# A change to a kernel

A Trainium2 kernel in raw Bass. Each change is traced through the code before it is run; then its result is given, and at the end why.

## The inputs

From the reference program:

~~~python
kernel_name = 'mk_audio_tower_d1_tok_audfeat2048_r4_5bfe39'
~~~

The reference program's inputs, by name, type and shape:

~~~text
x: float32 [64, 750, 1]
L0_tok_W: float32 [512, 128]
L0_tok_b: float32 [512]
L0_attn_Wq: float32 [512, 512]
L0_attn_Wk: float32 [512, 128]
L0_attn_Wv: float32 [512, 128]
L0_attn_Wo: float32 [512, 512]
L0_ffn_gate_w: float32 [8, 512]
L0_ffn_gate_bias: float32 [8]
L0_ffn_shared_gw: float32 [1408, 512]
L0_ffn_shared_dw: float32 [512, 704]
L0_ffn_up_w: float32 [8, 704, 512]
L0_ffn_down_w: float32 [8, 512, 352]
~~~

## The kernel

This version passes the check below. Parts that the changes do not touch are left out, as marked.

~~~python
from contextlib import ExitStack
import numpy as np
import concourse.bass as bass
from concourse import mybir
from concourse.alu_op_type import AluOpType as ALU
F32 = mybir.dt.float32
F32R = mybir.dt.float32r
BF16 = mybir.dt.bfloat16
I32 = mybir.dt.int32
U32 = mybir.dt.uint32
ACT = mybir.ActivationFunctionType
AX = mybir.AxisListType
P = 128
BATCH, SEQ = 64, 750
PATCH, STRIDE = 128, 64
NPOS = (SEQ - PATCH) // STRIDE + 1
TOK = BATCH * NPOS
D = 512
KC = D // P
TT = TOK // P
NKV, NGRP, HD = 4, 4, 32
THETA = 10000.0
QK = (NKV * NGRP + NKV) * HD
QKV = QK + NKV * HD
EPS = 1e-5
GB = 3
GQ = GB * NPOS
GK = 32
NG = -(-BATCH // GB)
TG = 4
AT = -(-NG // TG)
AG = [min(TG, NG - TG * a) for a in range(AT)]
TOKP = NG * GQ + GK
QROWS = NGRP * GQ
NEG = -1e30
E = 8
H = 352
SH = 2
HC = [P, P, H - 2 * P]
UPW = KC * 2 * H
WA = UPW + 2 * D
SLOT = UPW + 3 * D
NSLOT = SH + E
NB = (2 * TOK + E * (P - 1)) // P
EARLY = 3
J0 = SH * EARLY
LATE = SH * (TT - EARLY)
TMIN = 2 * TOK // P
FIRST_FRONT = 4
EARLY_SLOT = 8
PLACES = [4, 5, 6, 7, 8, 9, 2, 3]
WRAP = 6
HI_BITS = -4096
WCH = [2 * H] * KC + [D] * 3
W_SPLITS = [0, 1, 2, 2] + [0, 0, 1, 1, 2, 2] + [3]
assert sum(W_SPLITS) == SH * len(WCH)
C_ID, C_TRI, C_ONE, C_MASK = 0, P, 2 * P, 3 * P
C_REV = C_MASK + GK
C_THR = C_REV + E
C_BLK = C_THR + TT
C_HEAD = C_BLK + NB + 1
C_ROPE = C_HEAD + NKV
C_END = C_ROPE + TT * 2 * HD
def build(nc, xT, tok_w, tok_b, consts, wqkv, wo, gate_w, gate_b, wa, wb, out):
    x_disp = nc.dram_tensor("x_disp", [(NB + 1) * P, D], F32, kind="Internal").ap()
    y_disp = nc.dram_tensor("y_disp", [NB * P, D], F32, kind="Internal").ap()
    out_rows = out.rearrange("b n d -> (b n) d")
    ctx = ExitStack()
    with ctx:
        def sb(name, shape, dt=F32):
            return ctx.enter_context(nc.sbuf_tensor(name, shape, dt))
        def sem(name):
            return ctx.enter_context(nc.semaphore(name))
        AUX = 2 * WCH[0] + 3 * P
        with ExitStack() as first:
            split = [first.enter_context(nc.sbuf_tensor(f"split{s}", [P, SLOT], F32R)) for s in range(NSLOT)]
            split.append(first.enter_context(nc.sbuf_tensor("split_aux", [P, AUX], F32R)))
# ... lines 78 to 80 left out
        def f32(o, n, rows=P):
            for t, start in ((aux, NSLOT * SLOT), (expert_w, SH * SLOT), (shared_w, 0)):
                if o >= start:
                    return t[0:rows, o - start:o - start + n]
        def parts(o, n, rows=P):
            s = min(o // SLOT, NSLOT)
            return split[s][0:rows, o - s * SLOT:o - s * SLOT + n]
        wtmp_at = NSLOT * SLOT
        wtmp = [f32(wtmp_at + u * WCH[0], WCH[0]) for u in range(2)]
# ... lines 90 to 110 left out
        wtop = sb("wtop", [P, 2, TT])
# ... lines 112 to 114 left out
        ps = ctx.enter_context(nc.psum_tensor("ps", [P, 8, 512], F32))
# ... lines 116 to 119 left out
        thr = cst[:, C_THR:C_THR + TT]
        blki = cst[:, C_BLK:C_BLK + NB + 1]
        headm = cst[:, C_HEAD:C_HEAD + NKV]
        at = [FIRST_FRONT * SLOT]
        def front(n):
            at[0] += n
            return f32(at[0] - n, n)
        wqkv_sb = front(KC * QKV).rearrange("p (k n) -> p k n", k=KC)
        wo_sb = front(NGRP * D).rearrange("p (g n) -> p g n", g=NGRP)
        xnT = front(KC * TOKP).rearrange("p (k t) -> p k t", k=KC)
        yT = xnT
        QT = front(NGRP * TOKP)
        KT = front(TOKP)
        VT = front(TOKP)
        PT = [front(TG * QROWS) for _ in range(2)]
        KD, VD, VB = ([front(TG * P) for _ in range(2)] for _ in range(3))
        assert at[0] <= EARLY_SLOT * SLOT
        at[0] = EARLY_SLOT * SLOT
        praw = front(NPOS * BATCH)
        pT = front(TOK)
        ropeA, ropeB = praw, pT
        tokw = front(D)
        tokb = front(D)
        rope = front(TT * 2 * HD).rearrange("p (i c d) -> p i c d", i=TT, c=2)
        qkv = [front(QKV) for _ in range(2)]
        assert at[0] <= (NSLOT - 1) * SLOT
        at[0] = (NSLOT - 1) * SLOT
        xn = front(TT * D).rearrange("p (i d) -> p i d", i=TT)
        prob_at = at[0]
        prob = [front(TG * P) for _ in range(2)]
        assert at[0] <= NSLOT * SLOT
        at[0] = prob_at
        def routing(n):
            return front(n)
        sc, sbias, t0, t1, sel1, sel2, msel, pos = (routing(TT * E) for _ in range(8))
        m1, m2, r1, r2, wsum = (routing(TT) for _ in range(5))
# ... lines 156 to 163 left out
        def x_at(i):
            if i < EARLY:
                return EARLY_SLOT * SLOT + i * 2 * D
            return wtmp_at if i == EARLY else EARLY_SLOT * SLOT
        def xh(i):
            return parts(x_at(i), D).rearrange("p (k t) -> p k t", k=KC)
        def xl(i):
            return parts(x_at(i) + D, D).rearrange("p (k t) -> p k t", k=KC)
# ... lines 172 to 175 left out
        def tmp(late, n):
            return (xb if late else yb)[:, 0:n]
        lo_early, lo_late = (2, 3), (4, 5)
        def wchunk(s, n, view):
            return view(s * SLOT + sum(WCH[:n]), WCH[n], HC[2] if n == len(WCH) - 1 else P)
        l_x, l_tokw, l_tokb, l_cst, l_rope = (sem(n) for n in ("l_x", "l_tokw", "l_tokb", "l_cst", "l_rope"))
        l_qkv, l_wo, l_gate = sem("l_qkv"), sem("l_wo"), sem("l_gate")
        l_slot = [sem(f"l_slot{s}") for s in range(NSLOT)]
        l_again = sem("l_again")
        zeroed, scattered, xb_loaded = sem("zeroed"), sem("scattered"), sem("xb_loaded")
        experts_loaded = sem("experts_loaded")
        all_stored = sem("all_stored")
# ... lines 188 to 202 left out
        def pair(name):
            return [sem(name), sem("late_" + name)]
        g_done, u_done, hT_ps, y_done = pair("g_done"), pair("u_done"), pair("hT_ps"), pair("y_done")
        silu_done, hT_ready = pair("silu_done"), pair("hT_ready")
        h_done, y_used = pair("h_done"), pair("y_used")
        htmp_ready, hl_ready = pair("htmp_ready"), pair("hl_ready")
        wtmp_ready, wl_ready, xtmp_ready, xl_ready = (sem(n) for n in ("wtmp_ready", "wl_ready", "xtmp_ready", "xl_ready"))
        wh_ready, xh_ready = sem("wh_ready"), sem("xh_ready")
        two_through = sem("two_through")
        late_wl_ready = sem("late_wl_ready")
        def proj_bank(i):
            return (4, 6, 0)[i % 3]
        def tiles_of(a):
            return min(TT, -(-(TG * (a + 1) * GQ + GK) // P))
        def up(s, k, half):
            return parts(s * SLOT + (2 * k + half) * H, H)
        def down(s, c):
            return parts(s * SLOT + UPW + c * D, D, HC[c])
        block = ctx.enter_context(nc.Block())
        @block.sync
        def _(sp):
            sp.dma_start(praw.rearrange("p (n b) -> p n b", n=NPOS),
                         bass.AP(xT.tensor, 0, [[BATCH, P], [STRIDE * BATCH, NPOS], [1, BATCH]])).then_inc(l_x, 16)
            sp.dma_start(tokb, bass.AP(tok_b.tensor, 0, [[0, P], [1, D]])).then_inc(l_tokb, 16)
            sp.dma_start(wqkv_sb, wqkv).then_inc(l_qkv, 16)
            sp.dma_start(gw[:], gate_w).then_inc(l_gate, 16)
            sp.dma_start(gb[:], bass.AP(gate_b.tensor, 0, [[0, P], [1, E]])).then_inc(l_gate, 16)
            def load_slot(s, w):
                sp.dma_start(f32(s * SLOT, WA), wa[w]).then_inc(l_slot[s], 16)
                sp.dma_start(f32(s * SLOT + WA, D, HC[2]), wb[w]).then_inc(l_slot[s], 16)
            def load_experts(first, last):
                for e in range(first, last):
                    load_slot(PLACES[e], SH + e)
            load_slot(0, 0)
            sp.dma_start(wo_sb, wo).then_inc(l_wo, 16)
            load_slot(1, 1)
            sp.wait_ge(zero_ready, 1)
            sp.dma_start(x_disp.rearrange("(b p) d -> p b d", p=P),
                         bass.AP(xb, 0, [[D, P], [0, NB + 1], [1, D]])).then_inc(zeroed, 16)
            sp.dma_start(y_disp[TMIN * P:, :].rearrange("(b p) d -> p b d", p=P),
                         bass.AP(xb, 0, [[D, P], [0, NB - TMIN], [1, D]])).then_inc(zeroed, 16)
            sp.wait_ge(wo_done, TT)
            load_experts(0, PLACES.index(EARLY_SLOT))
            sp.wait_ge(scattered, 2 * TT * 16)
            sp.wait_ge(blk_ready, 1)
            sp.dma_start(xb[:], x_disp[0:P, :]).then_inc(xb_loaded, 16)
            sp.wait_ge(u_done[0], J0)
            load_experts(PLACES.index(EARLY_SLOT), WRAP)
            last_b = sp.value_load(trip[0:1, 0:1], min_val=TMIN - 1, max_val=NB - 1)
            def load_x(b):
                sp.wait_ge(xbT_ps, b)
                sp.dma_start(xb[:], x_disp[bass.ds(b * P, P), :]).then_inc(xb_loaded, 16)
            def store_y(b):
                sp.wait_ge(y_used[0], b + (EARLY + 1))
                sp.dma_start(y_disp[bass.ds(b * P, P), :], yb[:]).then_inc(y_stored, 16)
            load_x(1)
            sp.wait_ge(y_done[0], EARLY)
            load_experts(WRAP, E)
            load_x(2)
# ... lines 262 to 265 left out
            store_y(last_b)
            sp.wait_ge(y_stored, last_b * 16 + 16)
            sp.sem_inc(all_stored, 1)
            for i in range(TT):
# ... lines 270 to 273 left out
        def _(pe):
            mm = nc.tensor.matmul
            def transposes(dst, srcs, ident_ap):
                for o, src in zip(dst, srcs):
                    last = nc.tensor.transpose(o, src, ident_ap)
                return last
# ... lines 280 to 285 left out
            def norm_T(i):
                pe.wait_ge(xn_ready, i + 1)
                pe.wait_ge(l_cst, 16)
                if i >= 2:
                    pe.wait_ge(xnT_ready, i - 1)
                b = 2 + i % 2
                transposes([ps[:, b, k * P:(k + 1) * P] for k in range(KC)],
                           [xn[:, i, k * P:(k + 1) * P] for k in range(KC)], ident).then_inc(xnT_ps, 1)
# ... lines 294 to 306 left out
            def rope_T(i):
                pe.wait_ge(qkr_ready, i + 1)
                pe.wait_ge(v_ready, i + 1)
                b = proj_bank(i)
                r = qkv[i % 2]
                transposes([ps[:, b + c // 4, (c % 4) * P:(c % 4 + 1) * P] for c in range(6)],
                           [r[:, c * P:(c + 1) * P] for c in range(6)], ident).then_inc(ropeT_ps, 1)
            def scores(a):
                n = AG[a] * P
                if a >= 2:
                    pe.wait_ge(sub_done, a - 1)
                mm(ps[0:QROWS, a % 2, 0:n], identb[0:QROWS, 0:QROWS],
                   maskb[0:QROWS, :].unsqueeze(1).to_broadcast([QROWS, AG[a] * NKV, GK]), start=True, stop=False)
                pe.wait_ge(kd_ready, a + 1)
                for j in range(AG[a]):
                    t = (TG * a + j) * GQ
                    last = mm(ps[0:QROWS, a % 2, j * P:(j + 1) * P], QT[:, t * NGRP:(t + GQ) * NGRP], KD[a % 2][:, j * P:(j + 1) * P],
                              start=False, stop=(j == AG[a] - 1))
                last.then_inc(s_done, 1)
            def value_blocks(a):
                pe.wait_ge(vd_ready, a + 1)
                if a >= 1:
                    pe.wait_ge(vb_ready, a)
                transposes([ps[:, 2, j * P:(j + 1) * P] for j in range(AG[a])],
                           [VD[a % 2][:, j * P:(j + 1) * P] for j in range(AG[a])], ident).then_inc(vB_ps, 1)
            def prob_T(a):
                pe.wait_ge(prob_ready, a + 1)
                if a >= 2:
                    pe.wait_ge(pT_ready, a - 1)
                transposes([ps[:, 4 + a % 2, j * QROWS:(j + 1) * QROWS] for j in range(AG[a])],
                           [prob[a % 2][0:QROWS, j * P:(j + 1) * P] for j in range(AG[a])],
                           ident[0:QROWS, 0:QROWS]).then_inc(pT_ps, 1)
            def prob_v(a):
                pe.wait_ge(pT_ready, a + 1)
                pe.wait_ge(vb_ready, a + 1)
                if a >= 1:
                    pe.wait_ge(yT_ready, a)
                for j in range(AG[a]):
                    c = slice(j * QROWS, (j + 1) * QROWS)
                    last = mm(ps[:, 6, c], VB[a % 2][:, j * P:(j + 1) * P], PT[a % 2][:, c], start=True, stop=True)
                last.then_inc(pv_done, 1)
            def out_proj(i):
                pe.wait_ge(yT_ready, min(i + 2, AT))
                pe.wait_ge(l_wo, 16)
                pe.wait_ge(resid_done, i) if i >= 1 else pe.wait_ge(xnT_ready, TT)
                for g in range(NGRP):
                    last = mm(ps[:, 3, :], yT[:, g, i * P:(i + 1) * P], wo_sb[:, g, :],
                              start=(g == 0), stop=(g == NGRP - 1))
                last.then_inc(wo_done, 1)
            def norm2_T(i):
                pe.wait_ge(xn2_ready, i + 1)
                if i >= 1:
                    pe.wait_ge(x2T_ready, i)
                transposes([ps[:, 7, k * P:(k + 1) * P] for k in range(KC)],
                           [xn[:, i, k * P:(k + 1) * P] for k in range(KC)], ident).then_inc(x2T_ps, 1)
# ... lines 362 to 391 left out
            def logits(i):
                if i == 0:
                    pe.wait_ge(l_gate, 32)
                    pe.wait_ge(yT_ready, AT)
                pe.wait_ge(x2T_ready, i + 1)
                for k in range(KC):
                    last = mm(ps[:, 6, i * E:(i + 1) * E], xn2T[:, k, i * P:(i + 1) * P], gw[:, k, :],
                              start=(k == 0), stop=(k == KC - 1))
                last.then_inc(logit_done, 1)
            def ranks():
                pe.wait_ge(sel_ready, 1)
                mm(ps[:, 7, 0:TT * E], tri, msel, start=True, stop=True)
                mm(ps[:, 7, TT * E:2 * TT * E], ones, msel, start=True, stop=True).then_inc(rank_done, 1)
            def gate_up(ph, half, xk, w):
                for k in range(KC):
                    last = mm(ps[:, half, 0:H], xk(k), w(k, half), start=(k == 0), stop=(k == KC - 1))
                last.then_inc((u_done if half else g_done)[ph], 1)
            def hidden_T(ph, j):
                for c in range(3):
                    last = nc.tensor.transpose(ps[:, 4, c * P:(c + 1) * P], hg[:, c * P:(c + 1) * P], ident)
                last.then_inc(hT_ps[ph], 1)
            def down_proj(ph, j, w):
                pe.wait_ge(hT_ready[ph], j + 1)
                for c in range(3):
                    last = mm(ps[:, 5, :], hT[0:HC[c], c, :], w(c), start=(c == 0), stop=(c == 2))
                last.then_inc(y_done[ph], 1)
            def block_T(b):
                pe.wait_ge(xb_loaded, (b + 1) * 16)
                transposes([ps[:, 7, k * P:(k + 1) * P] for k in range(KC)],
                           [xb[:, k * P:(k + 1) * P] for k in range(KC)], ident).then_inc(xbT_ps, 1)
            def split_product(o, x_hi, x_lo, w_hi, w_lo, first, final):
                mm(o, x_hi, w_hi, start=first, stop=False)
                mm(o, x_hi, w_lo, start=False, stop=False)
                return mm(o, x_lo, w_hi, start=False, stop=final)
            def shared_gate_up(ph, j, half):
                i, s = j // SH + EARLY * ph, j % SH
                lo = (lo_early, lo_late)[ph][s]
                if half == 0 and s == 0:
                    pe.wait_ge(xh_ready, i + 1)
                    pe.wait_ge(xl_ready, i + 1)
                for k in range(KC):
                    last = split_product(ps[:, half, 0:H], xh(i)[:, k, :], xl(i)[:, k, :], up(s, k, half),
                                         up(lo, k, half), k == 0, k == KC - 1)
                last.then_inc((u_done if half else g_done)[ph], 1)
            def shared_down(ph, j):
                s = j % SH
                lo = (lo_early, lo_late)[ph][s]
                if s == 0 and j > 0:
                    pe.wait_ge(y_used[ph], j // SH)
                pe.wait_ge(hl_ready[ph], j + 1)
                pe.wait_ge(hT_ready[ph], j + 1)
                for c in range(3):
                    t = slice(c * P, (c + 1) * P)
                    last = split_product(ps[:, 5, :], hh[0:HC[c], t], hl[0:HC[c], t], down(s, c),
                                         down(lo, c), s == 0 and c == 0, s == SH - 1 and c == 2)
                if s == SH - 1:
                    last.then_inc(y_done[ph], 1)
            pe.wait_ge(sub_done, AT)
            for j in range(J0):
                if j < SH:
                    pe.wait_ge(wh_ready, (j + 1) * len(WCH))
                if j > 0:
                    pe.wait_ge(h_done[0], j)
                shared_gate_up(0, j, 0)
                if j == 0:
                    logits(0)
                if j > 0:
                    hidden_T(0, j - 1)
                shared_gate_up(0, j, 1)
                if j == 0:
                    norm2_T(TT - 1)
                    logits(1)
                    logits(2)
                    pe.wait_ge(pT_ready, AT)
                if j == 1:
                    logits(3)
                    logits(4)
                if j > 0:
                    shared_down(0, j - 1)
                if j == 2:
                    ranks()
            def entry(table, b, n):
                return pe.value_load(table[0:1, b:b + 1] if isinstance(b, int) else table[0:1, bass.ds(b, 1)],
                                     min_val=0, max_val=n)
            def expert_up(s):
                return lambda k, half: expert_w[:, bass.ds(s * SLOT + (k * 2 * H + half * H), H)]
            def expert_down(s):
                return lambda c: expert_w[0:HC[c], bass.ds(s * SLOT + (UPW + c * D), D)]
            def expert_step(b, tail):
                e, w = entry(blk, b, E - 1), expert_up(entry(place, b, E - 1))
                pe.wait_ge(experts_loaded, e + 1)
                pe.wait_ge(xbT_ready, b + 1)
                pe.wait_ge(h_done[0], b + J0)
                gate_up(0, 0, lambda k: xbT[:, k, :], w)
                hidden_T(0, b + (J0 - 1))
                gate_up(0, 1, lambda k: xbT[:, k, :], w)
                block_T(b + 1)
                tail()
            def expert_tail(b):
                w = expert_down(entry(place, b, E - 1))
                pe.wait_ge(y_used[0], b + EARLY)
                down_proj(0, b + J0, w)
            pe.wait_ge(slot_ready, 1)
# ... lines 495 to 497 left out
            last_b = pe.value_load(trip[0:1, 0:1], min_val=TMIN - 1, max_val=NB - 1)
            with pe.Fori(1, last_b + 1) as b:
                expert_step(b, lambda: expert_tail(b - 1))
            pe.wait_ge(late_wl_ready, 4)
            for j in range(LATE):
                pe.wait_ge(h_done[0], last_b + (J0 + 1)) if j == 0 else pe.wait_ge(h_done[1], j)
                shared_gate_up(1, j, 0)
                hidden_T(0, last_b + J0) if j == 0 else hidden_T(1, j - 1)
                shared_gate_up(1, j, 1)
                if j == 0:
                    expert_tail(last_b)
                    pe.wait_ge(y_used[0], last_b + (EARLY + 1))
                else:
                    shared_down(1, j - 1)
# ... lines 512 to 515 left out
        def _(act):
            act.dma_start(tokw, tok_w).then_inc(l_tokw, 16)
            act.dma_start(cst[:], consts[:, 0:C_ROPE]).then_inc(l_cst, 16)
            act.dma_start(rope, consts[:, C_ROPE:C_END].rearrange("p (i c d) -> p i c d", i=TT, c=2)).then_inc(l_rope, 16)
            copy = nc.scalar.copy
            act.wait_ge(l_cst, 16)
            copy(identb[:], ident)
            copy(maskb[:], cst[:, C_MASK:C_MASK + GK]).then_inc(bf_ready, 1)
            def norm_T(i):
                act.wait_ge(xnT_ps, i + 1)
                copy(xnT[:, :, i * P:(i + 1) * P], ps[:, 2 + i % 2, :].rearrange("p (k t) -> p k t", k=KC))\
                    .then_inc(xnT_ready, 1)
            def rope_T(i):
                act.wait_ge(ropeT_ps, i + 1)
                b = proj_bank(i)
                copy(QT[:, i * P * NGRP:(i + 1) * P * NGRP].rearrange("p (t g) -> p g t", g=NGRP),
                     ps[:, b, :].rearrange("p (g t) -> p g t", g=NGRP))
                copy(KT[:, i * P:(i + 1) * P], ps[:, b + 1, 0:P])
                copy(VT[:, i * P:(i + 1) * P], ps[:, b + 1, P:2 * P]).then_inc(qkT_ready, 1)
            def values(i):
                act.wait_ge(rope_ready, i + 1)
                if i >= 2:
                    act.wait_ge(ropeT_ps, i - 1)
                copy(qkv[i % 2][:, QK:], ps[:, proj_bank(i) + 1, QK - QKV // 2:QKV // 2]).then_inc(v_ready, 1)
            def weights_hi(n):
                act.wait_ge(wl_ready, n + 1)
                o, t = wchunk(n // len(WCH), n % len(WCH), parts), wtmp[n % 2]
                copy(o, t[0:o.shape[0], 0:o.shape[1]]).then_inc(wh_ready, 1)
            norm_T(0)
            norm_T(1)
# ... lines 546 to 548 left out
            chunk = 0
            for i in range(TT - 1):
                rope_T(i)
                values(i + 1)
                if i + 4 < TT:
                    norm_T(i + 4)
                for n in range(W_SPLITS[i]):
                    weights_hi(chunk + n)
                chunk += W_SPLITS[i]
            def exps(a):
                n = AG[a] * P
                act.wait_ge(sub_done, a + 1)
                p = prob[a % 2][0:QROWS, 0:n]
                nc.scalar.activation(p, p, ACT.Exp).then_inc(exp_done, 1)
            def values_out(a):
                act.wait_ge(pv_done, a + 1)
                t = TG * a * GQ
                o = yT[:, :, t:t + AG[a] * GQ]
                copy(o, ps[:, 6, 0:AG[a] * QROWS].rearrange("p (t g) -> p g t", g=NGRP)).then_inc(yT_ready, 1)
            def norm2_T(i):
                act.wait_ge(x2T_ps, i + 1)
                copy(xn2T[:, :, i * P:(i + 1) * P], ps[:, 7, :].rearrange("p (k t) -> p k t", k=KC))\
                    .then_inc(x2T_ready, 1)
            def value_blocks(a):
                act.wait_ge(vB_ps, a + 1)
                if a >= 2:
                    act.wait_ge(pv_done, a - 1)
                copy(VB[a % 2][:, 0:AG[a] * P], ps[:, 2, 0:AG[a] * P]).then_inc(vb_ready, 1)
            def rows_hi(i):
                act.wait_ge(xtmp_ready, i + 1)
                copy(xh(i).rearrange("p k t -> p (k t)"), tmp(i == TT - 1, D)).then_inc(xh_ready, 1)
            value_blocks(0)
# ... lines 581 to 601 left out
            def silu(ph, j):
                act.wait_ge(g_done[ph], j + 1)
                nc.scalar.activation(hg[:, 0:H], ps[:, 0, 0:H], ACT.Silu).then_inc(silu_done[ph], 1)
            def hidden_T(j):
                act.wait_ge(hT_ps[0], j + 1)
                copy(hT.rearrange("p c t -> p (c t)"), ps[:, 4, 0:3 * P]).then_inc(hT_ready[0], 1)
            def hidden_hi(ph, j):
                act.wait_ge(htmp_ready[ph], j + 1)
                copy(hh, tmp(ph, 3 * P)).then_inc(hT_ready[ph], 1)
            def shared_silu(ph, j):
                if j > 0:
                    act.wait_ge(hT_ps[ph], j)
                silu(ph, j)
                if j > 0:
                    hidden_hi(ph, j - 1)
            def block_T(b):
                act.wait_ge(xbT_ps, b + 1)
                copy(xbT[:], ps[:, 7, :].rearrange("p (k t) -> p k t", k=KC)).then_inc(xbT_ready, 1)
# ... lines 620 to 643 left out
        def _(dve):
            v = nc.vector
            steps = [0]
            def link(ins):
                steps[0] += 1
                ins.then_inc(dve_step, 1)
                dve.wait_ge(dve_step, steps[0])
# ... lines 651 to 653 left out
            def mean_var(i):
                link(v.bn_stats(stats[:, i % 2, :], hres[:, i, :]))
                v.bn_aggr(mv[:, i, :], stats[:, i % 2, :]).then_inc(stats_ready, 1)
            def embed(i):
                dve.wait_ge(tok_done, i + 1)
                if i == 0:
                    dve.wait_ge(l_tokb, 16)
                v.tensor_tensor(hres[:, i, :], ps[:, i % 2, :], tokb, ALU.add).then_inc(tok_used, 1)
                dve.wait_ge(tok_used, i + 1)
                mean_var(i)
            def normed(i, nth, done):
                dve.wait_ge(rstd_ready, nth + 1)
                v.tensor_scalar(xn[:, i, :], hres[:, i, :], mv[:, i, 0:1], rstd[:, i:i + 1],
                                ALU.subtract, ALU.mult).then_inc(done, 1)
            def rotate(i):
                dve.wait_ge(qk_done, i + 1)
                if i == 0:
                    dve.wait_ge(l_rope, 16)
                if i >= 1:
                    dve.wait_ge(qkr_ready, i)
                b = proj_bank(i)
                half, n = HD // 2, QKV // 2 // HD
                def table(c, d0, d1, h):
                    return rope[:, i, c, d0:d1].unsqueeze(1).to_broadcast([P, h, d1 - d0])
                for c, h0, h1 in ((0, 0, n), (1, n, QK // HD)):
                    h = h1 - h0
                    src = ps[:, b + c, 0:h * HD].rearrange("p (h d) -> p h d", d=HD)
                    A, B = (x[:, h0 * HD:h1 * HD].rearrange("p (h d) -> p h d", d=HD) for x in (ropeA, ropeB))
                    v.tensor_tensor(A, src, table(0, 0, HD, h), ALU.mult)
                    v.tensor_tensor(B[:, :, 0:half], src[:, :, half:HD], table(1, 0, half, h), ALU.mult)
                    last = v.tensor_tensor(B[:, :, half:HD], src[:, :, 0:half], table(1, half, HD, h), ALU.mult)
                last.then_inc(rope_ready, 1)
# ... lines 686 to 695 left out
            def split_weights(m):
                for n in range(chunks[0], chunks[0] + m):
                    c = n % len(WCH)
                    if c == 0:
                        dve.wait_ge(l_slot[n // len(WCH)], 32)
                    if n >= 2:
                        dve.wait_ge(wh_ready, n - 1)
                    w, lo = wchunk(n // len(WCH), c, f32), wchunk(lo_early[n // len(WCH)], c, parts)
                    t = wtmp[n % 2][0:w.shape[0], 0:w.shape[1]]
                    link(v.tensor_scalar(t.bitcast(I32), w.bitcast(I32), HI_BITS, None, ALU.bitwise_and))
                    v.tensor_tensor(lo, w, t, ALU.subtract).then_inc(wl_ready, 1)
                chunks[0] += m
            def split_rows(i):
                dve.wait_ge(x2T_ready, i + 1)
                if i >= 1:
                    dve.wait_ge(xh_ready, i)
                    dve.wait_ge(xl_ready, i)
                x, t = xn2T[:, :, i * P:(i + 1) * P], tmp(i == TT - 1, D).rearrange("p (k t) -> p k t", k=KC)
                v.tensor_scalar(t.bitcast(I32), x.bitcast(I32), HI_BITS, None, ALU.bitwise_and).then_inc(xtmp_ready, 1)
                dve.wait_ge(xtmp_ready, i + 1)
                v.tensor_tensor(xl(i), x, t, ALU.subtract).then_inc(xl_ready, 1)
            chunks = [0]
            for i in range(TT - 1):
                rotate(i)
                split_weights(W_SPLITS[i])
            def spread_k(a):
                n, t = AG[a], TG * a * GQ
                dve.wait_ge(qkT_ready, tiles_of(a))
                if a >= 2:
                    dve.wait_ge(s_done, a - 1)
                src = bass.AP(KT.tensor, KT.offset + t, [list(KT.ap[0]), [GQ, n], [0, NKV], [1, GK]])
                v.tensor_tensor(KD[a % 2][:, 0:n * P].rearrange("p (j n k) -> p j n k", j=n, k=GK), src, head_mask(n),
                                ALU.mult).then_inc(kd_ready, 1)
            def head_mask(n):
                return bass.AP(headm.tensor, headm.offset, [list(headm.ap[0]), [0, n], [1, NKV], [0, GK]])
            def cols(x):
                return x.rearrange("p (c k) -> p c k", k=GK)
            def soft_a(a):
                n = AG[a] * NKV
                dve.wait_ge(s_done, a + 1)
                s = cols(ps[0:QROWS, a % 2, 0:n * GK])
                link(v.tensor_reduce(nmax[0:QROWS, a % 2, 0:n], s, AX.X, ALU.max))
                if a >= 2:
                    dve.wait_ge(pT_ps, a - 1)
                v.tensor_tensor(cols(prob[a % 2][0:QROWS, 0:n * GK]), s,
                                nmax[0:QROWS, a % 2, 0:n].unsqueeze(2).to_broadcast([QROWS, n, GK]),
                                ALU.subtract).then_inc(sub_done, 1)
            def soft_b(a):
                n = AG[a] * NKV
                dve.wait_ge(exp_done, a + 1)
                p = cols(prob[a % 2][0:QROWS, 0:n * GK])
                link(v.tensor_reduce(esum[0:QROWS, a % 2, 0:n], p, AX.X, ALU.add))
                v.reciprocal(rden[0:QROWS, a % 2, 0:n], esum[0:QROWS, a % 2, 0:n]).then_inc(rden_ready, 1)
            def prob_T(a):
                dve.wait_ge(pT_ps, a + 1)
                if a >= 2:
                    dve.wait_ge(pv_done, a - 1)
                v.tensor_copy(PT[a % 2][:, 0:AG[a] * QROWS], ps[:, 4 + a % 2, 0:AG[a] * QROWS]).then_inc(pT_ready, 1)
            def residual(i):
                dve.wait_ge(wo_done, i + 1)
                v.tensor_tensor(hres[:, i, :], ps[:, 3, :], hres[:, i, :], ALU.add).then_inc(resid_done, 1)
                dve.wait_ge(resid_done, i + 1)
                mean_var(i)
# ... lines 759 to 785 left out
            def grid(x):
                return x.rearrange("p (i e) -> p i e", e=E)
            def over_experts(x):
                return x.unsqueeze(2).to_broadcast([P, TT, E])
            def over_tiles(x):
                return x.unsqueeze(1).to_broadcast([P, TT, E])
            def hidden(ph, j):
                dve.wait_ge(u_done[ph], j + 1)
                dve.wait_ge(silu_done[ph], j + 1)
                v.tensor_tensor(hg[:, 0:H], ps[:, 1, 0:H], hg[:, 0:H], ALU.mult).then_inc(h_done[ph], 1)
            def split_hidden(ph, j):
                dve.wait_ge(hT_ps[ph], j + 1)
                if j >= 1:
                    dve.wait_ge(hT_ready[ph], j)
                    dve.wait_ge(hl_ready[ph], j)
                else:
                    dve.wait_ge(xh_ready, (EARLY + 1, TT)[ph])
                    dve.wait_ge(xl_ready, (EARLY + 1, TT)[ph])
                h, t = ps[:, 4, 0:3 * P], tmp(ph, 3 * P)
                v.tensor_scalar(t.bitcast(I32), h.bitcast(I32), HI_BITS, None, ALU.bitwise_and)\
                    .then_inc(htmp_ready[ph], 1)
                dve.wait_ge(htmp_ready[ph], j + 1)
                v.tensor_tensor(hl, h, t, ALU.subtract).then_inc(hl_ready[ph], 1)
            def shared_y(ph, i):
                dve.wait_ge(y_done[ph], i + 1)
                t = i + EARLY * ph
                v.tensor_tensor(hres[:, t, :], ps[:, 5, :], hres[:, t, :], ALU.add).then_inc(y_used[ph], 1)
            def expert_y(b, stored):
                dve.wait_ge(y_done[0], b + (EARLY + 1))
                dve.wait_ge(y_stored, stored)
                v.tensor_copy(yb[:], ps[:, 5, :]).then_inc(y_used[0], 1)
            hidden(0, 0)
            split_rows(EARLY)
            split_hidden(0, 0)
            hidden(0, 1)
            split_hidden(0, 1)
            dve.wait_ge(sig_done, 1)
            link(v.tensor_tensor(grid(sbias), grid(sc), over_tiles(gb[:]), ALU.add))
            for sel, m, r in ((sel1, m1, r1), (sel2, m2, r2)):
# ... lines 825 to 829 left out
                if sel is sel1:
                    link(v.scalar_tensor_tensor(out=sbias, in0=sel1, scalar=NEG, in1=sbias, op0=ALU.mult, op1=ALU.add))
            v.tensor_tensor(msel, sel1, sel2, ALU.add).then_inc(sel_ready, 1)
            for t, sel, c in ((t0, sel1, 0), (t1, sel2, 1)):
                link(v.tensor_tensor(t, sc, sel, ALU.mult))
                link(v.tensor_reduce(wtop[:, c, :], grid(t), AX.X, ALU.add))
            link(v.tensor_tensor(wsum, wtop[:, 0, :], wtop[:, 1, :], ALU.add))
            link(v.reciprocal(wsum, wsum))
            link(v.tensor_tensor(wtop[:], wtop[:], wsum.unsqueeze(1).to_broadcast([P, 2, TT]), ALU.mult))
            hidden(0, 2)
            shared_y(0, 0)
            split_hidden(0, 2)
            dve.wait_ge(rank_done, 1)
            tot = ps[:, 7, TT * E:2 * TT * E]
            link(v.tensor_reduce(cnt, tot.rearrange("p (i e) -> p e i", e=E), AX.X, ALU.add))
# ... lines 845 to 856 left out
                link(v.tensor_tensor(t, pos, sel, ALU.mult))
                link(v.tensor_reduce(slotf[:, c * TT:(c + 1) * TT], grid(t), AX.X, ALU.add))
            v.tensor_copy(slot_i[:].rearrange("p c i -> p (c i)"), slotf).then_inc(slot_ready, 1)
            bc = blkc.rearrange("p (b e) -> p b e", e=E)[0:1]
            link(v.tensor_tensor(bc, incl[0:1].unsqueeze(1).to_broadcast([1, NB + 1, E]),
                                 blki[0:1].unsqueeze(2).to_broadcast([1, NB + 1, E]), ALU.is_le))
            link(v.tensor_reduce(blkf[0:1], bc, AX.X, ALU.add))
# ... lines 864 to 868 left out
                                        op0=ALU.add, op1=ALU.add))
            link(v.tensor_scalar(trip[0:1, 1:2], incl[0:1, 1:2], float(EARLY), None, ALU.add))
            v.tensor_scalar(trip[0:1, 0:1], incl[0:1, E - 1:E], -1.0, None, ALU.add).then_inc(blk_ready, 1)
            for j in range(3, J0):
                hidden(0, j)
                if j % SH == 0:
                    shared_y(0, j // SH - 1)
# ... lines 876 to 880 left out
            hidden(0, J0 + 1)
            dve.wait_ge(y_done[0], EARLY + 1)
            v.tensor_copy(yb[:], ps[:, 5, :]).then_inc(y_used[0], 1)
            with dve.Fori(2, last_b + 1) as b:
# ... lines 885 to 888 left out
            def combine(i):
                for c in range(2):
                    ins = v.scalar_tensor_tensor(out=hres[:, i, :], in0=yg[:, c, i, :], scalar=wtop[:, c, i:i + 1],
                                                 in1=hres[:, i, :], op0=ALU.mult, op1=ALU.add)
                    if c == 0 or i == TT - 1:
                        link(ins)
                    else:
                        ins.then_inc(out_ready, 1)
# ... lines 897 to 913 left out
        def _(pool):
# ... lines 915 to 920 left out
            g.memset(KT[:, TOK:TOKP], 0.0)
            g.memset(VT[:, TOK:TOKP], 0.0).then_inc(pad_ready, 1)
            pool.wait_ge(const_ready, 1)
            def inv_std(i, nth):
                pool.wait_ge(stats_ready, nth + 1)
                g.tensor_scalar(rstd[:, i:i + 1], mv[:, i, 1:2], EPS, None, ALU.add).then_inc(pool_step, 1)
                steps[0] += 1
                pool.wait_ge(pool_step, steps[0])
                g.tensor_tensor(rstd[:, i:i + 1], rstd[:, i:i + 1], halfneg[:], ALU.pow).then_inc(rstd_ready, 1)
            def rotate(i):
                pool.wait_ge(rope_ready, i + 1)
                if i >= 2:
                    pool.wait_ge(ropeT_ps, i - 1)
                g.tensor_tensor(qkv[i % 2][:, 0:QK], ropeA, ropeB, ALU.add).then_inc(qkr_ready, 1)
            for i in range(TT):
                inv_std(i, i)
            for i in range(TT - 1):
                rotate(i)
            def spread_v(a):
                n, t = AG[a], TG * a * GQ
                pool.wait_ge(qkT_ready, tiles_of(a))
                if a >= 2:
                    pool.wait_ge(vB_ps, a - 1)
                src = bass.AP(VT.tensor, VT.offset + t, [list(VT.ap[0]), [GQ, n], [0, NKV], [1, GK]])
                own = bass.AP(headm.tensor, headm.offset, [list(headm.ap[0]), [0, n], [1, NKV], [0, GK]])
                g.tensor_tensor(VD[a % 2][:, 0:n * P].rearrange("p (j n k) -> p j n k", j=n, k=GK), src, own,
                                ALU.mult).then_inc(vd_ready, 1)
            def normalise(a):
                n = AG[a] * NKV
                pool.wait_ge(rden_ready, a + 1)
                p = prob[a % 2][0:QROWS, 0:n * GK].rearrange("p (c k) -> p c k", k=GK)
                g.tensor_tensor(p, p, rden[0:QROWS, a % 2, 0:n].unsqueeze(2).to_broadcast([QROWS, n, GK]), ALU.mult)\
                    .then_inc(prob_ready, 1)
            pool.wait_ge(pad_ready, 1)
            pool.wait_ge(l_cst, 16)
            spread_v(0)
            spread_v(1)
# ... lines 958 to 966 left out
            inv_std(TT - 1, 2 * TT - 1)
            pool.wait_ge(zeroed, 32)
            pool.wait_ge(slot_ready, 1)
            for c in range(2):
                for i in range(TT):
# ... lines 972 to 974 left out
            for s in PLACES:
                pool.wait_ge(l_slot[s], 32)
                pool.sem_inc(experts_loaded, 1)
            units = pool.value_load(trip[0:1, 1:2], min_val=EARLY, max_val=EARLY + NB)
            pool.wait_ge(y_done[0], units)
            pool.sem_inc(two_through, 1)
            pool.wait_ge(two_through, 1)
            for s in range(SH):
                o = lo_late[s] * SLOT
                pool.dma_start(f32(o, WA), wa[s]).then_inc(l_again, 16)
                pool.dma_start(f32(o + WA, D, HC[2]), wb[s]).then_inc(l_again, 16)
            pool.wait_ge(l_again, 2 * SH * 16)
            pool.wait_ge(wh_ready, SH * len(WCH))
            for s in range(SH):
                o, h = lo_late[s] * SLOT, s * SLOT
                for c, n, rows in ((0, WA, P), (WA, D, HC[2])):
                    g.tensor_tensor(parts(o + c, n, rows), f32(o + c, n, rows), parts(h + c, n, rows).bitcast(F32),
                                    ALU.subtract).then_inc(late_wl_ready, 1)
            pool.wait_ge(all_stored, 1)
            for i in range(TT):
                for c in range(2):
# ... lines 996 to 1015 left out
    rows = table[np.arange(TOK) % NPOS].reshape(TT, P, 2 * HD)
    c[:, C_ROPE:C_END] = rows.transpose(1, 0, 2).reshape(P, TT * 2 * HD)
    return c
def kernel(x, L0_tok_W, L0_tok_b, L0_attn_Wq, L0_attn_Wk, L0_attn_Wv, L0_attn_Wo, L0_ffn_gate_w,
# ... lines 1020 to 1026 left out
    def chunks(m):
        return m.reshape(-1, P, m.shape[1]).transpose(1, 0, 2)
# ... lines 1029 to 1035 left out
    wa = np.stack([np.concatenate([chunks(u.T).reshape(P, UPW), chunks(d.T[:2 * P]).reshape(P, 2 * D)], 1)
                   for u, d in zip(ups, dns)])
    wb = np.stack([d.T[2 * P:] for d in dns])
# ... lines 1039 to 1042 left out
    for name, v in ins:
        v = np.ascontiguousarray(v)
        arrays[name + "_in"] = v
        args.append(nc.dram_tensor(name + "_in", v.shape, mybir.dt.from_np(v.dtype), kind="ExternalInput").ap())
    out = nc.dram_tensor("out_0", (BATCH, NPOS, D), F32, kind="ExternalOutput").ap()
# ... lines 1048 to 1051 left out
~~~

## The check

Each version is built for the chip and then run in the instruction-level simulator with its race detector on. The run must end, and the outputs must be finite and agree with the reference within bounds. A version can fail by a data race, a semaphore race, a deadlock, NaN or inf, wrong values, a read of memory that it has not written, or a refusal by the build. The simulator fills memory that was never written with NaN and refuses most reads of bytes that still belong to an earlier tile.

## Change 1, to the kernel above

~~~diff
--- before.py
+++ after.py
@@ -46,13 +46,13 @@
 J0 = SH * EARLY
 LATE = SH * (TT - EARLY)
 TMIN = 2 * TOK // P
-FIRST_FRONT = 4
+PROJ_SLOT, SCORE_SLOT = 4, 5
 EARLY_SLOT = 8
 PLACES = [4, 5, 6, 7, 8, 9, 2, 3]
 WRAP = 6
 HI_BITS = -4096
 WCH = [2 * H] * KC + [D] * 3
-W_SPLITS = [0, 1, 2, 2] + [0, 0, 1, 1, 2, 2] + [3]
+W_SPLITS = [0, 2, 3, 2] + [0, 0, 1, 1, 2, 1] + [2]
 assert sum(W_SPLITS) == SH * len(WCH)
 C_ID, C_TRI, C_ONE, C_MASK = 0, P, 2 * P, 3 * P
 C_REV = C_MASK + GK
@@ -120,30 +120,37 @@
         thr = cst[:, C_THR:C_THR + TT]
         blki = cst[:, C_BLK:C_BLK + NB + 1]
         headm = cst[:, C_HEAD:C_HEAD + NKV]
-        at = [FIRST_FRONT * SLOT]
+        at = [0]
         def front(n):
             at[0] += n
             return f32(at[0] - n, n)
+        def start(s):
+            assert at[0] <= s * SLOT
+            at[0] = s * SLOT
+        start(PROJ_SLOT)
         wqkv_sb = front(KC * QKV).rearrange("p (k n) -> p k n", k=KC)
-        wo_sb = front(NGRP * D).rearrange("p (g n) -> p g n", g=NGRP)
-        xnT = front(KC * TOKP).rearrange("p (k t) -> p k t", k=KC)
-        yT = xnT
-        QT = front(NGRP * TOKP)
-        KT = front(TOKP)
-        VT = front(TOKP)
-        PT = [front(TG * QROWS) for _ in range(2)]
-        KD, VD, VB = ([front(TG * P) for _ in range(2)] for _ in range(3))
-        assert at[0] <= EARLY_SLOT * SLOT
-        at[0] = EARLY_SLOT * SLOT
         praw = front(NPOS * BATCH)
         pT = front(TOK)
         ropeA, ropeB = praw, pT
+        start(SCORE_SLOT)
+        QT = front(NGRP * TOKP)
+        KD = [front(TG * P) for _ in range(2)]
+        start(SCORE_SLOT + 1)
+        VD, VB = ([front(TG * P) for _ in range(2)] for _ in range(2))
+        wo_sb = front(NGRP * D).rearrange("p (g n) -> p g n", g=NGRP)
+        start(SCORE_SLOT + 2)
+        xnT = front(KC * TOKP).rearrange("p (k t) -> p k t", k=KC)
+        yT = xnT
+        PT = [front(TG * QROWS) for _ in range(2)]
+        start(EARLY_SLOT)
         tokw = front(D)
         tokb = front(D)
         rope = front(TT * 2 * HD).rearrange("p (i c d) -> p i c d", i=TT, c=2)
         qkv = [front(QKV) for _ in range(2)]
-        assert at[0] <= (NSLOT - 1) * SLOT
-        at[0] = (NSLOT - 1) * SLOT
+        at[0] = EARLY_SLOT * SLOT + EARLY * 2 * D
+        KT = front(TOKP)
+        start(NSLOT - 1)
+        VT = front(TOKP)
         xn = front(TT * D).rearrange("p (i d) -> p i d", i=TT)
         prob_at = at[0]
         prob = [front(TG * P) for _ in range(2)]
@@ -181,7 +188,7 @@
         l_x, l_tokw, l_tokb, l_cst, l_rope = (sem(n) for n in ("l_x", "l_tokw", "l_tokb", "l_cst", "l_rope"))
         l_qkv, l_wo, l_gate = sem("l_qkv"), sem("l_wo"), sem("l_gate")
         l_slot = [sem(f"l_slot{s}") for s in range(NSLOT)]
-        l_again = sem("l_again")
+        l_again = sem("l_again0"), sem("l_again1")
         zeroed, scattered, xb_loaded = sem("zeroed"), sem("scattered"), sem("xb_loaded")
         experts_loaded = sem("experts_loaded")
         all_stored = sem("all_stored")
@@ -206,7 +213,8 @@
         silu_done, hT_ready = pair("silu_done"), pair("hT_ready")
         h_done, y_used = pair("h_done"), pair("y_used")
         htmp_ready, hl_ready = pair("htmp_ready"), pair("hl_ready")
-        wtmp_ready, wl_ready, xtmp_ready, xl_ready = (sem(n) for n in ("wtmp_ready", "wl_ready", "xtmp_ready", "xl_ready"))
+        wtmp_ready, xtmp_ready, xl_ready = (sem(n) for n in ("wtmp_ready", "xtmp_ready", "xl_ready"))
+        wl_ready = [sem(f"wl_ready{s}") for s in range(SH)]
         wh_ready, xh_ready = sem("wh_ready"), sem("xh_ready")
         two_through = sem("two_through")
         late_wl_ready = sem("late_wl_ready")
@@ -241,8 +249,12 @@
                          bass.AP(xb, 0, [[D, P], [0, NB + 1], [1, D]])).then_inc(zeroed, 16)
             sp.dma_start(y_disp[TMIN * P:, :].rearrange("(b p) d -> p b d", p=P),
                          bass.AP(xb, 0, [[D, P], [0, NB - TMIN], [1, D]])).then_inc(zeroed, 16)
+            sp.wait_ge(ropeT_ps, TT)
+            load_experts(0, 1)
+            sp.wait_ge(s_done, AT)
+            load_experts(1, 2)
             sp.wait_ge(wo_done, TT)
-            load_experts(0, PLACES.index(EARLY_SLOT))
+            load_experts(2, PLACES.index(EARLY_SLOT))
             sp.wait_ge(scattered, 2 * TT * 16)
             sp.wait_ge(blk_ready, 1)
             sp.dma_start(xb[:], x_disp[0:P, :]).then_inc(xb_loaded, 16)
@@ -454,22 +466,21 @@
                     pe.wait_ge(h_done[0], j)
                 shared_gate_up(0, j, 0)
                 if j == 0:
-                    logits(0)
+                    for i in range(TT - 2):
+                        logits(i)
+                if j == 1:
+                    logits(TT - 1)
                 if j > 0:
                     hidden_T(0, j - 1)
                 shared_gate_up(0, j, 1)
                 if j == 0:
                     norm2_T(TT - 1)
-                    logits(1)
-                    logits(2)
+                    logits(TT - 2)
                     pe.wait_ge(pT_ready, AT)
-                if j == 1:
-                    logits(3)
-                    logits(4)
+                if j == 2:
+                    ranks()
                 if j > 0:
                     shared_down(0, j - 1)
-                if j == 2:
-                    ranks()
             def entry(table, b, n):
                 return pe.value_load(table[0:1, b:b + 1] if isinstance(b, int) else table[0:1, bass.ds(b, 1)],
                                      min_val=0, max_val=n)
@@ -498,7 +509,7 @@
             last_b = pe.value_load(trip[0:1, 0:1], min_val=TMIN - 1, max_val=NB - 1)
             with pe.Fori(1, last_b + 1) as b:
                 expert_step(b, lambda: expert_tail(b - 1))
-            pe.wait_ge(late_wl_ready, 4)
+            pe.wait_ge(late_wl_ready, SH * len(WCH))
             for j in range(LATE):
                 pe.wait_ge(h_done[0], last_b + (J0 + 1)) if j == 0 else pe.wait_ge(h_done[1], j)
                 shared_gate_up(1, j, 0)
@@ -538,7 +549,7 @@
                     act.wait_ge(ropeT_ps, i - 1)
                 copy(qkv[i % 2][:, QK:], ps[:, proj_bank(i) + 1, QK - QKV // 2:QKV // 2]).then_inc(v_ready, 1)
             def weights_hi(n):
-                act.wait_ge(wl_ready, n + 1)
+                act.wait_ge(wl_ready[n // len(WCH)], n % len(WCH) + 1)
                 o, t = wchunk(n // len(WCH), n % len(WCH), parts), wtmp[n % 2]
                 copy(o, t[0:o.shape[0], 0:o.shape[1]]).then_inc(wh_ready, 1)
             norm_T(0)
@@ -702,8 +713,11 @@
                         dve.wait_ge(wh_ready, n - 1)
                     w, lo = wchunk(n // len(WCH), c, f32), wchunk(lo_early[n // len(WCH)], c, parts)
                     t = wtmp[n % 2][0:w.shape[0], 0:w.shape[1]]
-                    link(v.tensor_scalar(t.bitcast(I32), w.bitcast(I32), HI_BITS, None, ALU.bitwise_and))
-                    v.tensor_tensor(lo, w, t, ALU.subtract).then_inc(wl_ready, 1)
+                    v.tensor_scalar(t.bitcast(I32), w.bitcast(I32), HI_BITS, None, ALU.bitwise_and)\
+                        .then_inc(wtmp_ready, 1)
+                    if n >= len(WCH):
+                        dve.wait_ge(wtmp_ready, n + 1)
+                        v.tensor_tensor(lo, w, t, ALU.subtract).then_inc(wl_ready[1], 1)
                 chunks[0] += m
             def split_rows(i):
                 dve.wait_ge(x2T_ready, i + 1)
@@ -818,7 +832,6 @@
             split_rows(EARLY)
             split_hidden(0, 0)
             hidden(0, 1)
-            split_hidden(0, 1)
             dve.wait_ge(sig_done, 1)
             link(v.tensor_tensor(grid(sbias), grid(sc), over_tiles(gb[:]), ALU.add))
             for sel, m, r in ((sel1, m1, r1), (sel2, m2, r2)):
@@ -830,15 +843,9 @@
                 if sel is sel1:
                     link(v.scalar_tensor_tensor(out=sbias, in0=sel1, scalar=NEG, in1=sbias, op0=ALU.mult, op1=ALU.add))
             v.tensor_tensor(msel, sel1, sel2, ALU.add).then_inc(sel_ready, 1)
-            for t, sel, c in ((t0, sel1, 0), (t1, sel2, 1)):
-                link(v.tensor_tensor(t, sc, sel, ALU.mult))
-                link(v.tensor_reduce(wtop[:, c, :], grid(t), AX.X, ALU.add))
-            link(v.tensor_tensor(wsum, wtop[:, 0, :], wtop[:, 1, :], ALU.add))
-            link(v.reciprocal(wsum, wsum))
-            link(v.tensor_tensor(wtop[:], wtop[:], wsum.unsqueeze(1).to_broadcast([P, 2, TT]), ALU.mult))
+            split_hidden(0, 1)
             hidden(0, 2)
             shared_y(0, 0)
-            split_hidden(0, 2)
             dve.wait_ge(rank_done, 1)
             tot = ps[:, 7, TT * E:2 * TT * E]
             link(v.tensor_reduce(cnt, tot.rearrange("p (i e) -> p e i", e=E), AX.X, ALU.add))
@@ -857,6 +864,8 @@
                 link(v.tensor_tensor(t, pos, sel, ALU.mult))
                 link(v.tensor_reduce(slotf[:, c * TT:(c + 1) * TT], grid(t), AX.X, ALU.add))
             v.tensor_copy(slot_i[:].rearrange("p c i -> p (c i)"), slotf).then_inc(slot_ready, 1)
+            split_hidden(0, 2)
+            hidden(0, 3)
             bc = blkc.rearrange("p (b e) -> p b e", e=E)[0:1]
             link(v.tensor_tensor(bc, incl[0:1].unsqueeze(1).to_broadcast([1, NB + 1, E]),
                                  blki[0:1].unsqueeze(2).to_broadcast([1, NB + 1, E]), ALU.is_le))
@@ -869,7 +878,14 @@
                                         op0=ALU.add, op1=ALU.add))
             link(v.tensor_scalar(trip[0:1, 1:2], incl[0:1, 1:2], float(EARLY), None, ALU.add))
             v.tensor_scalar(trip[0:1, 0:1], incl[0:1, E - 1:E], -1.0, None, ALU.add).then_inc(blk_ready, 1)
-            for j in range(3, J0):
+            for t, sel, c in ((t0, sel1, 0), (t1, sel2, 1)):
+                link(v.tensor_tensor(t, sc, sel, ALU.mult))
+                link(v.tensor_reduce(wtop[:, c, :], grid(t), AX.X, ALU.add))
+            link(v.tensor_tensor(wsum, wtop[:, 0, :], wtop[:, 1, :], ALU.add))
+            link(v.reciprocal(wsum, wsum))
+            link(v.tensor_tensor(wtop[:], wtop[:], wsum.unsqueeze(1).to_broadcast([P, 2, TT]), ALU.mult))
+            split_hidden(0, 3)
+            for j in range(4, J0):
                 hidden(0, j)
                 if j % SH == 0:
                     shared_y(0, j // SH - 1)
@@ -934,8 +950,17 @@
                 g.tensor_tensor(qkv[i % 2][:, 0:QK], ropeA, ropeB, ALU.add).then_inc(qkr_ready, 1)
             for i in range(TT):
                 inv_std(i, i)
+            def split_weights(m):
+                for n in range(chunks[0], min(chunks[0] + m, len(WCH))):
+                    pool.wait_ge(wtmp_ready, n + 1)
+                    w = wchunk(0, n, f32)
+                    g.tensor_tensor(wchunk(lo_early[0], n, parts), w, wtmp[n % 2][0:w.shape[0], 0:w.shape[1]],
+                                    ALU.subtract).then_inc(wl_ready[0], 1)
+                chunks[0] += m
+            chunks = [0]
             for i in range(TT - 1):
                 rotate(i)
+                split_weights(W_SPLITS[i])
             def spread_v(a):
                 n, t = AG[a], TG * a * GQ
                 pool.wait_ge(qkT_ready, tiles_of(a))
@@ -979,17 +1004,20 @@
             pool.wait_ge(y_done[0], units)
             pool.sem_inc(two_through, 1)
             pool.wait_ge(two_through, 1)
-            for s in range(SH):
-                o = lo_late[s] * SLOT
-                pool.dma_start(f32(o, WA), wa[s]).then_inc(l_again, 16)
-                pool.dma_start(f32(o + WA, D, HC[2]), wb[s]).then_inc(l_again, 16)
-            pool.wait_ge(l_again, 2 * SH * 16)
             pool.wait_ge(wh_ready, SH * len(WCH))
-            for s in range(SH):
-                o, h = lo_late[s] * SLOT, s * SLOT
-                for c, n, rows in ((0, WA, P), (WA, D, HC[2])):
-                    g.tensor_tensor(parts(o + c, n, rows), f32(o + c, n, rows), parts(h + c, n, rows).bitcast(F32),
-                                    ALU.subtract).then_inc(late_wl_ready, 1)
+            loads = [(s, n) for s in range(SH) for n in range(len(WCH))]
+            def load_again(i):
+                s, n = loads[i]
+                w, c0 = wchunk(lo_late[s], n, f32), sum(WCH[:n])
+                src = wb[s] if n == len(WCH) - 1 else wa[s][:, c0:c0 + WCH[n]]
+                pool.dma_start(w, src).then_inc(l_again[i % 2], 16)
+            load_again(0)
+            for i, (s, n) in enumerate(loads):
+                if i + 1 < len(loads):
+                    load_again(i + 1)
+                pool.wait_ge(l_again[i % 2], (i // 2 + 1) * 16)
+                g.tensor_tensor(wchunk(lo_late[s], n, parts), wchunk(lo_late[s], n, f32),
+                                wchunk(s, n, parts).bitcast(F32), ALU.subtract).then_inc(late_wl_ready, 1)
             pool.wait_ge(all_stored, 1)
             for i in range(TT):
                 for c in range(2):
~~~

### Trace

1. Hunks in order.
 - Constants: `FIRST_FRONT` becomes `PROJ_SLOT, SCORE_SLOT`; `W_SPLITS` is regrouped.
 - Layout: praw/pT move to slot 4; QT, KD to slot 5; VD, VB, wo to slot 6; xnT/yT, PT to slot 7; KT to slot 8 after the early rows; VT to slot 9 before xn.
 - Semaphores: `l_again` becomes a pair; `wl_ready` becomes a list of two.
 - SP: slot 4 loads after `ropeT_ps`, slot 5 after `s_done`, slots 6 and 7 after `wo_done`.
 - PE: logits and ranks are reordered (banks 6, 7); the wait on `late_wl_ready` becomes 14.
 - Act: `weights_hi` waits on `wl_ready[n // 7]`.
 - DVE: the mask increments `wtmp_ready` and subtracts only for n >= 7; split_hidden, hidden and the wtop sums move.
 - Pool: new `split_weights` for shared expert 0; late reloads by chunk.

2. Constants. NPOS = 622 // 64 + 1 = 10, TOK = 640, TT = 5, KC = 4, TOKP = 22 * 30 + 32 = 692, AT = 6, SLOT = 2816 + 1536 = 4352. `WCH` has 7 entries. `W_SPLITS` sums to 7 + 5 + 2 = 14, so the assert holds.

3. Do the new places fit?
 - Slot 4: 3072 + 640 + 640 = 4352, exactly full.
 - Slot 5: 2768 + 1024 = 3792.
 - Slot 6: 2048 + 2048 = 4096.
 - Slot 7: 2768 + 960 = 3728.
 - Slot 8: 2880 before KT, which spans 3072 to 3764.
 - Slot 9: 692 + 2560 + 1024 = 4276.

 Every printed `start` assertion holds. The routing area begins at 3252 and has 1100 columns; the printed part uses 345. The rest of that list is left out.

4. Does the early load of slot 4 overwrite live data? `sp.wait_ge(ropeT_ps, TT)` follows PE's fifth `rope_T`, which waits `qkr_ready` 5, so Pool has read ropeA and ropeB, and the projections from wqkv have finished before that. Slot 5 waits `s_done` 6, after the last matmul on QT and KD. Slots 6 and 7 wait `wo_done` 5, after VB, PT, wo and yT have been read. These close on those waits.

5. Do the early rows hit KT? `x_at(2)` ends at 2 * 1024 + 1024 = 3072, where KT begins. Disjoint.

6. DVE and Pool split. For n < 7 DVE masks into `wtmp[n % 2]`, Pool waits `wtmp_ready` n + 1, subtracts, and increments `wl_ready[0]`; Act waits that, copies, and increments `wh_ready`. Reuse of `wtmp` is guarded by `dve.wait_ge(wh_ready, n - 1)`, which implies that Pool has read the old contents. Data order is sound, so what remains is whether the waits can all be met.

7. The loops run by hand. All three engines use groups 0, 2, 3, 2 for i = 0..3.
 - DVE i = 0: `rotate(0)`, no chunk.
 - DVE i = 1: `rotate(1)`, n = 0, 1 with no `wh_ready` wait; `rope_ready` is 2.
 - DVE i = 2: `rotate(2)` brings `rope_ready` to 3; then n = 2 waits `wh_ready` 1, n = 3 waits 2, n = 4 waits 3.
 - Act i = 0: `rope_T(0)`, `values(1)` (needs `rope_ready` 2), no chunk.
 - Act i = 1: `rope_T(1)`, `values(2)` (needs `rope_ready` 3, met), `weights_hi(0)`, `weights_hi(1)`; `wh_ready` becomes 2.
 - Act i = 2: `rope_T(2)`, then `values(3)`, whose line is `act.wait_ge(rope_ready, i + 1)`, so 4. Only after it come `weights_hi(2)`, (3), (4).

 So DVE at n = 4 needs `wh_ready` 3, which only `weights_hi(2)` gives. Act reaches that only past `values(3)`, which needs `rope_ready` 4. That increment is the last instruction of DVE's `rotate(3)`, in trip i = 3, behind the n = 4 wait.

8. Can anything break the ring? `rope_ready` is incremented once per `rotate`, and the loop starting at `rotate(0)` is printed whole. `wh_ready` is incremented only in `weights_hi`, in `chunk` order. Waits stand in each engine's own stream, and the Trainium skill's overview gives each engine its own instruction stream and program counter, synchronised through semaphores, so neither engine can skip ahead. Pool does not help: `wl_ready[0]` can reach 4 after chunks 2 and 3 while Act is still before `weights_hi(2)`.

 With the old groups 0, 1, 2, 2, DVE at i = 2 ran n = 1, 2 and needed only `wh_ready` 1, given by Act in trip 1. At i = 3 it needed 3 for n = 4, which Act's trip 2 supplied after `rotate(3)`. The old counts therefore drain, and the new group of three at i = 2 over two `wtmp` buffers does not.

9. Remaining places, briefly. Late reload: `l_again[i % 2]` reaches 16 per chunk in its parity; load i + 1 goes to the other semaphore, and load i + 2 is issued only after the wait for i, so no two loads in flight share one. `late_wl_ready` gets 14 increments, matching PE's wait of `SH * len(WCH)`.

 `ranks()` now precedes `shared_down(0, 1)` at j = 2. Its `sel_ready` comes from DVE before `split_hidden(0, 1)`. `sig_done` depends on the logits, the last of which is now issued at j = 1 before `hidden_T(0, 0)`. DVE's `split_hidden(0, 0)` needs that transpose and stands before the `sig_done` wait, so nothing circular shows there. The wtop sums move after `blk_ready`; their readers in `combine` come later still.

10. Weighing. The space, reuse and late-load questions close. The ring in step 7 does not depend on timing: DVE waits `wh_ready` 3, Act waits `rope_ready` 4, and each increment lies behind the other's wait, early in the kernel. The forecast is a run that stops there with both engines waiting.

Verdict before the run: it deadlocks (chance of passing: 3 in 100).

### Result

The version deadlocked.

~~~text
DeadlockException: Deadlock detected!
simulate(): machine quiescent with 7 timeline(s) still parked — deadlock:
  Core 0: DVE waits for ACT, ACT waits for DVE.
  The program has branches, so an instruction said to be still to come may never run.
  Core 0: DVE is stuck at I-1562 (TensorScalarPtr, kernel.py:716): wh_ready (Sem204) is 2 and must be >= 3. ACT I-1299 (TensorCopy, kernel.py:554) would add 1, but comes 2 instructions after I-1296, where ACT is stuck; 11 more instructions would add to it.
  Core 0: ACT is stuck at I-1296 (EventSemaphore, just before kernel.py:550): rope_ready (Sem158) is 3 and must be >= 4. DVE I-1570 (TensorTensor, kernel.py:695) would add 1, but comes 7 instructions after I-1562, where DVE is stuck; 1 more instruction would add to it.
  Core 0: SP is stuck at I-66 (DMACopy, kernel.py:239): ropeT_ps (Sem135) is 3 and must be >= 5. PE I-299 (Matmult, kernel.py:290) would add 1, but comes 6 instructions after I-293, where PE is stuck; 1 more instruction would add to it.
  Core 0: PL is stuck at I-2071 (TensorTensor, kernel.py:957): wtmp_ready (Sem199) is 4 and must be >= 5. DVE I-1562 (TensorScalarPtr, kernel.py:716) would add 1, but DVE is stuck at it; 9 more instructions would add to it.
  Core 0: PE is stuck at I-293 (EventSemaphore, just before kernel.py:290): qkr_ready (Sem175) is 3 and must be >= 4. PL I-2074 (TensorTensor, kernel.py:950) would add 1, but comes 2 instructions after I-2071, where PL is stuck; 1 more instruction would add to it.
~~~

## Trying a fix

Step 7 found it: DVE I-1562 is chunk n = 4 needing `wh_ready` 3; ACT I-1296 is `values(3)` needing `rope_ready` 4. In this loop, with Act's `values(i + 1)` ahead of its `weights_hi` calls, no trip may hold over two chunks. Since Pool's printed calls must cover seven, the third chunk's room comes from trip 0.

~~~diff
--- before.py
+++ after.py
@@ -53,5 +53,5 @@
 HI_BITS = -4096
 WCH = [2 * H] * KC + [D] * 3
-W_SPLITS = [0, 2, 3, 2] + [0, 0, 1, 1, 2, 1] + [2]
+W_SPLITS = [1, 2, 2, 2] + [0, 0, 1, 1, 2, 1] + [2]
 assert sum(W_SPLITS) == SH * len(WCH)
 C_ID, C_TRI, C_ONE, C_MASK = 0, P, 2 * P, 3 * P
~~~

With groups 1, 2, 2, 2, DVE's highest `wh_ready` waits in trips 1 to 3 are 1, 3 and 5, exactly what Act's preceding trips give. Pool still covers chunks 0 to 6, and the total stays 14. Chunk 0 now waits `l_slot[0]` in trip 0, but SP issues that load without a semaphore wait before it. The main risk is a later fault that the stop hid, in the moved routing work or left-out lines. Chance of passing: 77 in 100.

The patched version passed the check.

The pass confirms that the groups 1, 2, 2, 2 drain in this loop and that chunk 0 can run in trip 0; the patched version was not run on a chip. It cures the cycle without new waits. It gives up the change's group of three in trip 2, moving one chunk to trip 0.

## Why change 1 failed

In this loop a chunk may wait only for a `wh_ready` count that Act reaches before the `values` call that needs DVE's next `rotate`. With two `wtmp` buffers, and `values(i + 1)` ahead of `weights_hi` in Act's trip, that limits a trip to two chunks. The old groups kept to that limit. The rule comes from the code's waits, with the Trainium skill's overview stating that engines have their own streams and synchronise through semaphores. A chip would hang too (not run).

The trace in hindsight. The forecast was right: steps 7 and 8 decided it and hold, and Pool, which step 8 said could not help, was itself parked in the message. Step 3 left part of the routing list open, since its lines are left out. The patched version, which differs only in `W_SPLITS`, passed the check with the layout, early loads, late reloads and reordered logits of steps 3, 4, 5 and 9 unchanged, so what step 3 left open did no harm in that run; none of this was run on a chip. No second fault showed.

To carry over. When chunks are regrouped over trips that several engines share, with a ring of reused buffers, run each engine's trip in its printed order. Check that the release a chunk waits for does not sit behind a wait on that waiting engine's next trip.
